# A change to a kernel

A Trainium2 kernel in raw Bass. Each change is traced through the code before it is run; then its result is given, and at the end why.

## The inputs

From the reference program:

~~~python
kernel_name = 'mk_macaron_d1_jaxref_r8_d4f7f5'
_drawn_inputs = setup_inputs
def setup_inputs(seed: int=0):
    np.random.seed(seed)
    _w = jnp.asarray
    def _L0_attn_setup():
        import jax, jax.numpy as jnp
        import numpy as np
        import math
        N_HEADS = 16
        def _rope_cache(seq_len, head_dim, dtype):
            half = head_dim // 2
            inv_freq = 1.0 / 10000.0 ** (jnp.arange(half, dtype=jnp.float32) / half)
            t = jnp.arange(seq_len, dtype=jnp.float32)
            freqs = jnp.einsum('t,f->tf', t, inv_freq)
            cos = jnp.repeat(jnp.cos(freqs), 2, axis=-1).astype(dtype)
            sin = jnp.repeat(jnp.sin(freqs), 2, axis=-1).astype(dtype)
            return (cos, sin)
        def _rotate_half(x):
            x1 = x[..., ::2]
            x2 = x[..., 1::2]
            return jnp.stack((-x2, x1), axis=-1).reshape(x.shape)
        key = jax.random.key(seed)
        ks = jax.random.split(key, 5)
        B, T, D = (2, 256, 256)
        s = 1.0 / math.sqrt(D)
        return {'x': jax.random.normal(ks[0], (B, T, D), dtype=jnp.float32), 'Wq': jax.random.normal(ks[1], (D, D), dtype=jnp.float32) * s, 'Wk': jax.random.normal(ks[2], (D, D), dtype=jnp.float32) * s, 'Wv': jax.random.normal(ks[3], (D, D), dtype=jnp.float32) * s, 'Wo': jax.random.normal(ks[4], (D, D), dtype=jnp.float32) * s}
    _L0_attn_in = _L0_attn_setup()
    def _L0_ffn_setup():
        import jax, jax.numpy as jnp
        import numpy as np
        HIDDEN = 256
        INTER = 704
        B, S = (2, 256)
        def _ternary(key, shape):
            return jax.random.randint(key, shape, -1, 2).astype(jnp.float32)
        key = jax.random.key(seed)
        ks = jax.random.split(key, 7)
        x = jax.random.normal(ks[0], (B, S, HIDDEN), dtype=jnp.float32)
        gate_w = _ternary(ks[1], (INTER, HIDDEN))
        up_w = _ternary(ks[2], (INTER, HIDDEN))
        down_w = _ternary(ks[3], (HIDDEN, INTER))
        gate_s = jax.random.uniform(ks[4], (INTER,), minval=0.01, maxval=0.1, dtype=jnp.float32)
        up_s = jax.random.uniform(ks[5], (INTER,), minval=0.01, maxval=0.1, dtype=jnp.float32)
        down_s = jax.random.uniform(ks[6], (HIDDEN,), minval=0.01, maxval=0.1, dtype=jnp.float32)
        return {'x': x, 'gate_w': gate_w, 'up_w': up_w, 'down_w': down_w, 'gate_s': gate_s, 'up_s': up_s, 'down_s': down_s}
    _L0_ffn_in = _L0_ffn_setup()
    _d = {'L0_attn_x': _L0_attn_in['x'], 'L0_attn_Wq': _L0_attn_in['Wq'], 'L0_attn_Wk': _L0_attn_in['Wk'], 'L0_attn_Wv': _L0_attn_in['Wv'], 'L0_attn_Wo': _L0_attn_in['Wo'], 'L0_ffn_gate_w': _L0_ffn_in['gate_w'], 'L0_ffn_up_w': _L0_ffn_in['up_w'], 'L0_ffn_down_w': _L0_ffn_in['down_w'], 'L0_ffn_gate_s': _L0_ffn_in['gate_s'], 'L0_ffn_up_s': _L0_ffn_in['up_s'], 'L0_ffn_down_s': _L0_ffn_in['down_s']}
    _x0 = _d['L0_attn_x']
    _d['L0_attn_x'] = jax.random.normal(jax.random.fold_in(jax.random.key(seed), 1), (4, 1024, 256), dtype=_x0.dtype)
    del _x0
    return _d
def setup_inputs(seed=0):
    import zlib
    import numpy as np
    out = dict(_drawn_inputs(seed))
    spreads = {}
    factors = {}
    for name, (base, spread) in spreads.items():
        noise = np.random.default_rng([zlib.crc32(name.encode()), seed]).standard_normal(out[name].shape)
        drawn = base * np.exp(spread * noise) if base else spread * noise
        out[name] = jnp.asarray(drawn.astype(out[name].dtype))
    for name, factor in factors.items():
        out[name] = (out[name] * factor).astype(out[name].dtype)
    return out
~~~

## The kernel

This version passes the check below. Parts that the changes do not touch are left out, as marked.

~~~python
from contextlib import ExitStack
import numpy as np
import concourse.bass as bass
from concourse import mybir
from concourse.alu_op_type import AluOpType as ALU
F32 = mybir.dt.float32
F32R = mybir.dt.float32r
BF16 = mybir.dt.bfloat16
ACT = mybir.ActivationFunctionType
AX = mybir.AxisListType.X
P = 128
B, T, D = 4, 1024, 256
H, HD = 16, 16
INTER = 704
NT = B * T // P
BT = T // P
NI = 6
GUW = 2 * INTER
NG = 4
LAG = 1
CUT = 8
FEW = 0, 7
XTB = 5, 6
DNB = 0, 7
EPS = 1e-5
BIG = 1e30
class Sem:
    def __init__(self, handle):
        self.handle = handle
        self.n = 0
class Queue:
    def __init__(self):
        self.ops = []
        self.seen = {}
    def wait(self, *toks):
        for tok in toks:
            if tok is None:
                continue
            sem, val = tok
            if self.seen.get(sem, 0) < val:
                self.seen[sem] = val
                self.ops.append((None, sem, val))
    def do(self, fn, sem=None, by=1, general=False):
        self.ops.append((fn, sem, by) if not general else (fn, sem, by, True))
        if sem is not None:
            sem.n += by
            return (sem, sem.n)
        return None
    def mark(self):
        return len(self.ops)
    def play(self, eng, a=0, z=None, general=True):
        for op in self.ops[a:z]:
            fn, sem, val = op[:3]
            if len(op) == 4 and not general:
                continue
            if fn is None:
                eng.wait_ge(sem.handle, val)
            else:
                ins = fn()
                if sem is not None:
                    ins.then_inc(sem.handle, val)
class Ring:
    def __init__(self, bufs):
        self.bufs = bufs
        self.free = [[] for _ in bufs]
        self.at = -1
    def take(self):
        self.at = (self.at + 1) % len(self.bufs)
        return self.at, self.bufs[self.at], self.free[self.at]
def macaron(nc, x_in, wgu, wd, wqkv, wo, gsc, usc, dsc, ident_in, cos_in, sin_in, strip_in, out):
    ctx = ExitStack()
    with ctx:
        mem_base = 16512
        cursor = [mem_base]
        def place(name, shape, dt=F32, at=None):
            size = int(np.prod(shape[1:])) * (2 if dt == BF16 else 4)
            off = cursor[0] if at is None else at
            t = nc.alloc_sbuf_tensor_at(name, list(shape), dt, offset=off)
            if at is None:
                cursor[0] = (off + size + 31) // 32 * 32
                assert cursor[0] <= 229344, (name, cursor[0])
            return t
        sems = {}
        def sem(name):
            if name not in sems:
                sems[name] = Sem(ctx.enter_context(nc.semaphore(name)))
            return sems[name]
        PE, DVE, ACTE, POOL, SP = Queue(), Queue(), Queue(), Queue(), Queue()
        tn, ve, sc, gp = nc.tensor, nc.vector, nc.scalar, nc.gpsimd
        psum = ctx.enter_context(nc.psum_tensor("psum", [P, 8, 512], F32))
        X = place("X", [P, NT, D])
        IDT = place("IDT", [P, P])
        COS = place("COS", [P, BT, HD])
        SIN = place("SIN", [P, BT, HD])
        STRIP = place("STRIP", [P, 512])
        DS = place("DS", [P, D])
        GS = place("GS", [P, NI])
        US = place("US", [P, NI])
        NH = place("NH", [P, 4])
        ONE = place("ONE", [P, 1])
        FL = place("FL", [P, 4])
        FS = place("FS", [1, 1])
        FLAG = place("FLAG", [1, 2], mybir.dt.int32)
        WQH = place("WQH", [P, 2, 768], F32R)
        WQL = place("WQL", [P, 2, 768], F32R)
        WOH = place("WOH", [P, 2, D], F32R)
        WOL = place("WOL", [P, 2, D], F32R)
        raw1 = cursor[0]
        R = [place(f"R{i}", [P, BT, 2, 64]) for i in range(4)]
        V = [place("V0", [P, BT, 288])]
        XNA = place("XNa", [P, 2, D])
        LH = [place("LH", [P, 2, 2, P], F32R)]
        LL = [place("LL", [P, 2, 2, P], F32R)]
# ... lines 114 to 119 left out
        Q = [place("Q0", [P, 2, T], F32R)]
        K = [place("K0", [P, 2, 2, T], F32R)]
# ... lines 122 to 130 left out
        PT = [place(f"PT{i}", [P, 4, 512]) for i in range(3)]
        on0 = cursor[0]
        ON = [place(f"ON{i}", [P, BT, D]) for i in range(2)]
        os0 = cursor[0]
        OS = place("OS", [P, 512])
        nm_at = cursor[0]
        NMT = Ring([place("NMT", [8, 512], F32R)])
        NP = [place(f"NP{i}", [P, 2, 8, 4]) for i in range(2)]
        NM = [place(f"NM{i}", [P, 2, 4, 4, 2], F32R) for i in range(2)]
        RC = place("RC", [P, 16])
        ST = place("STa", [P, 2, 6])
        MV = place("MVa", [P, 2, 2])
        VE = place("VEa", [P, 2])
        RS = place("RSa", [P, 2])
        STF = place("STf", [P, 4, 6])
        MVF = place("MVf", [P, 4, 2])
        VEF = place("VEf", [P, 4])
        RSF = place("RSf", [P, 4])
        def f32(ap):
            return ap.bitcast(F32)
        def barrier():
            toks = [(s, s.n) for s in sems.values() if s.n]
            for q in (PE, DVE, ACTE, POOL, SP):
                q.wait(*toks)
        def load(name, dst, src):
            return SP.do(lambda: nc.sync.dma_start(dst, src), sem(name), 16)
        xsrc = x_in.rearrange("b (t p) d -> p (b t) d", p=P)
        xdst = out.rearrange("b (t p) d -> p (b t) d", p=P)
        xtok = [None] * NT
        psfree = [[] for _ in range(8)]
        def banks(*ids):
            r = Ring([psum[:, i, :] for i in ids])
            r.free = [psfree[i] for i in ids]
            return r
        def release(free, *toks):
            free[:] = [t for t in toks if t is not None]
        def layernorm_stats(tiles, ST, MV, VE, RS, free, tag):
            n = len(tiles)
            DVE.wait(*free)
            for i, t in enumerate(tiles):
                DVE.wait(xtok[t])
                a = DVE.do(lambda i=i, t=t: ve.bn_stats(ST[:, i, :], X[:, t, :]), sem("dve_bn" + tag))
# ... lines 173 to 176 left out
            v = DVE.do(lambda: ve.tensor_scalar(VE[:, 0:n], MV[:, 0:n, 1], EPS, None, ALU.add), sem("dve_var" + tag))
            POOL.wait(v, nh_tok)
            return POOL.do(lambda: gp.tensor_tensor(RS[:, 0:n], VE[:, 0:n], NH[:, 0:n], ALU.pow), sem("pool_rstd" + tag))
        def normalise(i, t, XN, MV, RS, rstd, tag):
            DVE.wait(rstd)
            return DVE.do(lambda: ve.tensor_scalar(XN[:, i, :], X[:, t, :], MV[:, i, 0:1], RS[:, i:i + 1],
                                                   ALU.subtract, ALU.mult), sem("dve_xn" + tag))
        POOL.do(lambda: gp.memset(ONE[:, :], 1.0), sem("pool_const"))
        nh_tok = POOL.do(lambda: gp.memset(NH[:, :], -0.5), sem("pool_const"))
        marks, flag_tok, raw_read, over = [], [], [], {}
        def flag_of_parts(WGL, WDL, wgl_tok, wdl_tok):
            DVE.wait(*wgl_tok)
            DVE.do(lambda: ve.tensor_reduce(out=FL[:, 0:1], in_=f32(WGL[:, :, :]), axis=mybir.AxisListType.XY, op=ALU.max,
                                            apply_absolute_value=True), sem("dve_flag"))
            DVE.wait(*wdl_tok)
            d = DVE.do(lambda: ve.tensor_reduce(out=FL[:, 1:2], in_=f32(WDL[:, :, :]), axis=mybir.AxisListType.XY,
                                                op=ALU.max, apply_absolute_value=True), sem("dve_flag"))
            DVE.wait(d)
            flag_tok.append(DVE.do(lambda: ve.tensor_scalar(FL[:, 2:4], FL[:, 0:2], 0.0, None, ALU.not_equal),
                                   sem("dve_flag")))
        def flag_of_all():
            PE.wait(flag_tok[0], nh_tok)
            bank, free = psum[:, 0, :], psfree[0]
            PE.wait(*free)
            t = PE.do(lambda: tn.matmul(bank[0:1, 0:2], ONE[:, 0:1], FL[:, 2:4], start=True, stop=True), sem("pe_flag"))
            DVE.wait(t)
            d = DVE.do(lambda: ve.tensor_reduce(out=FS[0:1, 0:1], in_=bank[0:1, 0:2], axis=AX, op=ALU.add), sem("dve_flag"))
            release(free, d)
            DVE.wait(d)
            flag_tok.append(DVE.do(lambda: ve.tensor_copy(FLAG[0:1, 0:1], FS[0:1, 0:1]), sem("dve_flag")))
        def ffn(ph):
            tag = f"_f{ph}"
            here = [None]
            def lay(name, shape, dt=F32, at=None):
                if at is not None:
                    here[0] = at
                size = int(np.prod(shape[1:])) * 4
                t = place(name + tag, shape, dt, at=here[0])
                here[0] += size
                return t
            first = ph == 1
            RG = lay("RG", [P, 2, GUW], at=raw1)
            if first:
                RD = lay("RD", [P, NI, D])
                RQ = lay("RQ", [P, 2, 768])
                RO = lay("RO", [P, 2, D])
                assert here[0] <= rot
                WGH = lay("WGH", [P, 2, GUW], F32R, at=q1)
                at = dict(WGL=None, XH=(gsplit, on0), HH=(qk0, pt0), G=rest1, WDL=on0 + 8192)
            else:
                WGH = lay("WGH", [P, 2, GUW], F32R)
                RD = lay("RD", [P, NI, D], at=rest1)
                at = dict(WGL=qk0, XN=rot, XH=(on0, gsplit), HH=(pt0, vk1), G=q1, T2=os0)
            WGL = lay("WGL", [P, 2, GUW], F32R, at=at["WGL"])
            WDH = lay("WDH", [P, NI, D], F32R)
            if not first:
                WDL = lay("WDL", [P, NI, D], F32R)
            XN = lay("XN", [P, 4, D], at=at.get("XN"))
            assert not first or here[0] <= gsplit
            XH, XL, HH, HL = [], [], [], []
            for i in range(2):
                XH.append(lay(f"XH{i}", [P, 2, 512], F32R, at=at["XH"][i]))
                XL.append(lay(f"XL{i}", [P, 2, 512], F32R))
                HH.append(lay(f"HH{i}", [P, NI, 512], F32R, at=at["HH"][i]))
                HL.append(lay(f"HL{i}", [P, NI, 512], F32R))
            G = [lay(f"G{i}", [P, 512], at=None if i else at["G"]) for i in range(2)]
            HF = [lay(f"HF{i}", [P, 512]) for i in range(2)]
            if first:
                WDL = lay("WDL", [P, NI, D], F32R, at=at["WDL"])
            T2 = [lay(f"T2{i}", [P, 2, D], at=None if i else at.get("T2")) for i in range(2)]
            assert not first or here[0] <= nm_at
            G, HF, T2 = Ring(G), Ring(HF), Ring(T2)
            ST, MV, VE, RS = STF, MVF, VEF, RSF
            xt = banks(*XTB)
            gu = banks(1, 2, 3, 4)
            dn = banks(*DNB)
            need = (lambda name: []) if first else (lambda name: over[name]())
            wg_cols = [(0, 384), (384, 768), (768, 1152), (1152, GUW)]
            wd_rows = [(0, 3), (3, NI)]
            tk = {"id": None, "sc": None, "ds": None}
            rg_tok, rd_tok, wgh_tok, wgl_tok, wdh_tok, wdl_tok = {}, {}, {}, {}, {}, {}
            def load_gate_up():
                src = wgu.rearrange("(k p) n -> p k n", p=P)
                SP.wait(*need("RG"))
                for i, (a, z) in enumerate(wg_cols):
                    rg_tok[i] = load(f"dma_rg{i}" + tag, RG[:, :, a:z], src[:, :, a:z])
            def load_down():
                src = wd.rearrange("(k p) n -> p k n", p=P)
                SP.wait(*need("RD"))
                for i, (a, z) in enumerate(wd_rows):
                    rd_tok[i] = load(f"dma_rd{i}" + tag, RD[:, a:z, :], src[:, a:z, :])
            def loads():
                def load_x(c):
                    tok = load(f"dma_x{c}", X[:, 4 * c:4 * c + 4, :], xsrc[:, 4 * c:4 * c + 4, :])
                    for t in range(4 * c, 4 * c + 4):
                        xtok[t] = tok
                for t in range(4):
                    xtok[t] = load(f"dma_x0{t}", X[:, t, :], xsrc[:, t, :])
                tk["id"] = ACTE.do(lambda: nc.scalar.dma_start(IDT[:, :], ident_in), sem("dma_id"), 16)
                load_gate_up()
                load("dma_sc", GS[:, :], gsc)
                tk["sc"] = load("dma_sc", US[:, :], usc)
                load_x(1)
                load_down()
                tk["ds"] = load("dma_ds", DS[:, :], dsc.unsqueeze(0).broadcast_to([P, D]))
                for c in range(2, 8):
                    load_x(c)
                tk["rq"] = load("dma_rq", RQ[:, :, :], wqkv.rearrange("(k p) n -> p k n", p=P))
                tk["ro"] = load("dma_ro", RO[:, :, :], wo.rearrange("(k p) n -> p k n", p=P))
                load("dma_tab", COS[:, :, :], cos_in)
                load("dma_tab", SIN[:, :, :], sin_in)
                load("dma_tab", STRIP[:, :], strip_in)
            def split(dst_h, dst_l, raw, tok, name):
                if first:
                    ACTE.wait(tok)
                    h = ACTE.do(lambda: sc.activation(dst_h, raw, ACT.Copy), sem("act_wh" + name))
                else:
                    DVE.wait(tok, *need("QK0"))
                    h = DVE.do(lambda: ve.tensor_copy(dst_h, raw), sem("dve_wh" + name))
                POOL.wait(h, *need("QK0"))
                return h, POOL.do(lambda: gp.tensor_tensor(dst_l, raw, f32(dst_h), ALU.subtract), sem("pool_wl" + name))
            def split_gate_up(i):
                c = slice(*wg_cols[i])
                wgh_tok[i], wgl_tok[i] = split(WGH[:, :, c], WGL[:, :, c], RG[:, :, c], rg_tok[i], tag)
            def split_down(i):
                c = slice(*wd_rows[i])
                wdh_tok[i], wdl_tok[i] = split(WDH[:, c, :], WDL[:, c, :], RD[:, c, :], rd_tok[i], tag)
            hz = {}
            def clear(i):
                DVE.wait(*need(f"HH{i}"))
                DVE.do(lambda: ve.memset(f32(HH[i][0:64, 5, :]), 0.0), sem("dve_hz" + tag))
                hz[i] = DVE.do(lambda: ve.memset(f32(HL[i][0:64, 5, :]), 0.0), sem("dve_hz" + tag))
            pe_xT = {}
            xh_tok, xl_tok = {}, {}
            gu_tok, dn_tok = {}, {}
            hl_tok, hh_tok = {}, {}
            st_free = []
            xn_tok = {}
            rstd = {}
            def ln_stats(c):
                rstd[c] = layernorm_stats(range(4 * c, 4 * c + 4), ST, MV, VE, RS, st_free, tag)
            def ln_norm(c, i):
                if i == 0:
                    DVE.wait(pe_xT.get((c - 1, 1)), *need("XN"))
                xn_tok[c, i] = normalise(i, 4 * c + i, XN, MV, RS, rstd[c], tag)
                if i == 3:
                    release(st_free, xn_tok[c, i])
            def transposes(c, kts=(0, 1)):
                PE.wait(tk["id"])
                for kt in kts:
                    _, bank, free = xt.take()
                    PE.wait(*free)
                    for i in range(4):
                        PE.wait(xn_tok[c, i])
                        tok = PE.do(lambda kt=kt, i=i, bank=bank: tn.transpose(
                            bank[:, i * P:(i + 1) * P], XN[:, i, kt * P:(kt + 1) * P], IDT[:, :]),
                            sem("pe_xT" + tag) if i == 3 else None)
                    pe_xT[c, kt] = tok
                    ACTE.wait(tok, gu_tok.get(c - 2), *need(f"XH{c % 2}"))
                    xh_tok[c, kt] = ACTE.do(lambda kt=kt, bank=bank: sc.activation(
                        XH[c % 2][:, kt, :], bank, ACT.Copy), sem("act_xh" + tag))
                    DVE.wait(xh_tok[c, kt], gu_tok.get(c - 2), *need(f"XH{c % 2}"))
                    xl_tok[c, kt] = DVE.do(lambda kt=kt, bank=bank: ve.tensor_tensor(
                        XL[c % 2][:, kt, :], bank, f32(XH[c % 2][:, kt, :]), ALU.subtract), sem("dve_xl" + tag))
                    release(free, xl_tok[c, kt])
            def up_matmuls(c, col, bank, free):
                part = next(i for i, (a, z) in enumerate(wg_cols) if a <= col < z)
                PE.wait(wgh_tok[part], wgl_tok[part], *free)
                parts = [(WGH, XH, 0, xh_tok), (WGL, XH, 0, xh_tok), (WGH, XL, 0, xl_tok),
                         (WGH, XH, 1, xh_tok), (WGL, XH, 1, xh_tok), (WGH, XL, 1, xl_tok)]
                for n, (w, x, kt, ready) in enumerate(parts):
                    PE.wait(ready[c, kt])
                    tok = PE.do(lambda kt=kt, w=w, x=x, n=n: tn.matmul(
                        bank, w[:, kt, col:col + P], x[c % 2][:, kt, :], start=(n == 0), stop=(n == 5)),
                        sem("pe_gu" + tag) if n == 5 else None, general=w is WGL)
                return tok
            def gate_up(c, i):
                _, gb, gfree = gu.take()
                gt = up_matmuls(c, 2 * P * i, gb, gfree)
                if i < 5:
                    _, ub, ufree = gu.take()
                    ut = up_matmuls(c, 2 * P * i + P, ub, ufree)
                    gp_, up_ = slice(0, P), slice(0, P)
                else:
                    ub, ut = gb, gt
                    gp_, up_ = slice(0, 64), slice(64, P)
                _, g, gf = G.take()
                _, hf, hfree = HF.take()
                ACTE.wait(gt, tk["sc"], *gf, *need("G"))
                a = ACTE.do(lambda: sc.activation(g[up_, :], gb[gp_, :], ACT.Silu, scale=GS[gp_, i:i + 1]),
                            sem("act_silu" + tag))
                if i < 5:
                    release(gfree, a)
                DVE.wait(a, ut, tk["sc"], *hfree, *need("G"))
                h = DVE.do(lambda: ve.scalar_tensor_tensor(hf[up_, :], ub[up_, :], US[up_, i:i + 1], g[up_, :],
                                                           ALU.mult, ALU.mult), sem("dve_h" + tag))
                release(ufree if i < 5 else gfree, h)
                release(gf, h)
                DVE.wait(h, hz[c % 2], dn_tok.get((c - 2, 1)), *need(f"HH{c % 2}"))
                hh_tok[c, i] = DVE.do(lambda: ve.tensor_copy(HH[c % 2][up_, i, :], hf[up_, :]), sem("dve_hh" + tag))
                q, en, name = (POOL, gp, "pool_hl") if i < 5 else (DVE, ve, "dve_hl")
                q.wait(hh_tok[c, i], hz[c % 2], dn_tok.get((c - 2, 1)), *need(f"HH{c % 2}"))
                hl_tok[c, i] = q.do(lambda: en.tensor_tensor(
                    HL[c % 2][up_, i, :], hf[up_, :], f32(HH[c % 2][up_, i, :]), ALU.subtract), sem(name + tag))
                release(hfree, hl_tok[c, i])
                if i == 5:
                    gu_tok[c] = ut
            def down(c, pr):
                _, bank, free = dn.take()
                PE.wait(*free)
                for tt in range(2):
                    n = 0
                    s = slice((2 * pr + tt) * P, (2 * pr + tt + 1) * P)
                    for i in range(NI):
                        for h, w, ready in ((HH, WDH, hh_tok), (HH, WDL, hh_tok), (HL, WDH, hl_tok)):
                            PE.wait(ready[c, i], wdl_tok[i // 3], wdh_tok[i // 3])
                            last = n == 17 and tt == 1
                            tok = PE.do(lambda tt=tt, i=i, h=h, w=w, n=n, s=s: tn.matmul(
                                bank[:, tt * D:(tt + 1) * D], h[c % 2][:, i, s], w[:, i, :],
                                start=(n == 0), stop=(n == 17)), sem("pe_dn" + tag) if last else None,
                                general=w is WDL)
                            n += 1
                dn_tok[c, pr] = tok
                _, t2, tfree = T2.take()
                DVE.wait(tok, tk["ds"], *tfree, *need("T2"))
                d = DVE.do(lambda: ve.scalar_tensor_tensor(
                    t2[:, :, :], bank.rearrange("p (a b) -> p a b", a=2), 0.5,
                    DS[:, :].unsqueeze(1).broadcast_to([P, 2, D]), ALU.mult, ALU.mult), sem("dve_t2" + tag))
                release(free, d)
                t = 4 * c + 2 * pr
                q, en, name = (DVE, ve, "dve_x") if (ph, c) == (2, 7) else (POOL, gp, "pool_x")
                q.wait(d, xn_tok[c, 3])
                a = q.do(lambda: en.tensor_tensor(X[:, t:t + 2, :], X[:, t:t + 2, :], t2[:, :, :], ALU.add),
                         sem(name + tag))
                release(tfree, a)
                xtok[t] = xtok[t + 1] = a
                if ph == 2:
                    SP.wait(a)
                    SP.do(lambda: nc.sync.dma_start(xdst[:, t:t + 2, :], X[:, t:t + 2, :]), sem("dma_out"), 16)
            def start():
                return [lambda: ln_stats(0), lambda: ln_norm(0, 0), lambda: ln_norm(0, 1), lambda: ln_norm(0, 2),
                        lambda: ln_norm(0, 3), lambda: transposes(0, (0,)), lambda: transposes(0, (1,))]
            def prepare():
                return ([lambda i=i: split_gate_up(i) for i in range(4)] + [lambda i=i: split_down(i) for i in range(2)])
            def main(beside):
                if not first:
                    marks.append(PE.mark())
                for c in range(8):
                    if first and c == 1:
                        PE.wait(flag_tok[1])
                        marks.append(PE.mark())
                    for i in range(NI):
                        if i == 0 and c < 2:
                            clear(c)
                        gate_up(c, i)
                        if c < 7 and i == 0:
                            ln_stats(c + 1)
                        if i in (1, 2):
                            if c < 7:
                                ln_norm(c + 1, 2 * i - 2)
                                ln_norm(c + 1, 2 * i - 1)
                            if c:
                                down(c - 1, i - 1)
                        if c < 7 and i in ((2, 3) if c else (3, 4)):
                            transposes(c + 1, (i - 2 if c else i - 3,))
                        if first and (c, i) == (0, 2):
                            flag_of_parts(WGL, WDL, list(wgl_tok.values()), list(wdl_tok.values()))
                        if first and (c, i) == (0, 4):
                            flag_of_all()
                        for f in beside.get((c, i), ()):
                            f()
                    if first and c == 1:
                        wq = split(WQH[:, :, :], WQL[:, :, :], RQ[:, :, :], tk["rq"], "_q")
                        wo_ = split(WOH[:, :, :], WOL[:, :, :], RO[:, :, :], tk["ro"], "_o")
                        raw_read.extend([*wgl_tok.values(), *wdl_tok.values(), wq[1], wo_[1]])
                down(7, 0)
                down(7, 1)
                marks.append(PE.mark())
            def last_reads():
                return dict(x0=[gu_tok[6]], x1=[gu_tok.get(7)], h0=[dn_tok[6, 1]], w=[gu_tok.get(7), dn_tok.get((7, 1))],
                            g=G.free[0] + G.free[1] + HF.free[0] + HF.free[1], t2=T2.free[0] + T2.free[1])
            return loads, load_gate_up, load_down, prepare, start, main, last_reads
        def attention():
# ... lines 460 to 465 left out
            def values_ones(i):
                POOL.wait(*raw_read)
                vone[i] = POOL.do(lambda: gp.memset(V[i][:, :, :], 1.0), sem("pool_ones"))
            def keys_zero(i, half):
                n = slice(512 * half, 512 * half + 512)
                ACTE.wait(tab, *qk_free[i, half])
                zero[i, half] = ACTE.do(lambda: sc.activation(
                    K[i][:, :, :, n], STRIP[:, :].unsqueeze(1).unsqueeze(1).broadcast_to([P, 2, 2, 512]), ACT.Copy,
                    scale=0.0), sem(f"act_kz{i}"))
            def keys_ones(i):
                rows = NMT.bufs[0]
                if i == 0:
                    one["rows"] = POOL.do(lambda: gp.memset(f32(rows[0:2, :]), 1.0), sem("pool_ones"))
                POOL.wait(one["rows"], zero[i, 0], zero[i, 1])
                src = f32(rows[0:2, :]).unsqueeze(1).broadcast_to([2, 2, 512])
                for hh in range(2):
                    for n in (slice(0, 512), slice(512, T)):
                        one[i] = POOL.do(lambda hh=hh, n=n, o=96 + 2 * hh: gp.dma_start(
                            f32(K[i][o:o + 2, :, hh, n]), src), sem(f"dma_one{i}"), 16)
                release(NMT.free[0], one[i])
# ... lines 486 to 493 left out
            def qkv_steps(b, pr):
# ... lines 495 to 497 left out
                def stats():
                    s["rstd"] = layernorm_stats(tiles, ST, MV, VE, RS, st_free, "_a")
                def norm():
                    DVE.wait(*xn_free)
                    for i, t in enumerate(tiles):
                        s["xn"] = normalise(i, t, XNA, MV, RS, s["rstd"], "_a")
                    release(st_free, s["xn"])
                def turn():
                    s["lh"] = lhs_parts(lambda i, kt: XNA[:, i, kt * P:(kt + 1) * P], s["xn"], xn_free)
                def qk(i):
# ... lines 508 to 521 left out
                    for g in range(NG):
                        POOL.wait(*r_read.get(NG * b + g - 6, []))
                    POOL.wait(d)
                    for g in range(NG):
                        dst = R[(NG * b + g) % 6][:, t, :, :].rearrange("p a (h d) -> p a h d", d=HD)
                        v1 = T1[:, :, :].rearrange("p (a h) d -> p a h d", a=2)[:, :, 4 * g:4 * g + 4, :]
                        v2 = T2A[:, :, :].rearrange("p (a h) d -> p a h d", a=2)[:, :, 4 * g:4 * g + 4, :]
                        for e in range(2):
                            e0, e1 = slice(8 * e, 8 * e + 8), slice(8 - 8 * e, 16 - 8 * e)
                            r = POOL.do(lambda dst=dst, v1=v1, v2=v2, e0=e0, e1=e1: gp.tensor_tensor(
                                dst[:, :, :, e0], v1[:, :, :, e0], v2[:, :, :, e1], ALU.add), sem("pool_r"))
                    release(t1_free, r)
                    r_tok[b, pr] = r
                def val():
                    k, hi, lo, lfree = s["lh"]
                    _, bank, free = use[0].take()
                    PE.wait(*free)
                    for i in range(2):
                        tok = product(bank[:, i * D:(i + 1) * D], i, 512, 256, k, hi, lo, WQH, WQL, wq_tok)
                    release(lfree, tok)
                    ACTE.wait(tok, vone[b % 2], *v_read.get(b - 2, []))
                    v_tok[b] = ACTE.do(lambda: sc.activation(
                        V[b % 2][:, 2 * pr:2 * pr + 2, 0:272].rearrange("p a (h n) -> p a h n", n=17)[:, :, :, 0:16],
                        bank.rearrange("p (a h n) -> p a h n", a=2, n=16), ACT.Copy), sem("act_v"))
                    release(free, v_tok[b])
                return [stats, norm, turn, lambda: qk(0), lambda: qk(1), val]
            def lhs_parts(src, ready, done):
                _, bank, free = use[0].take()
                k, _, lfree = lh.take()
                PE.wait(ready, *free)
                for kt in range(2):
                    for i in range(2):
                        last = kt == 1 and i == 1
                        o = (2 * kt + i) * P
                        tok = PE.do(lambda kt=kt, i=i, o=o: tn.transpose(bank[:, o:o + P], src(i, kt), IDT[:, :]),
                                    sem("pe_lT") if last else None)
                release(done, tok)
                b4 = bank.rearrange("p (k i n) -> p k i n", k=2, i=2)
                ACTE.wait(tok, *lfree)
                hi = ACTE.do(lambda: sc.activation(LH[k][:, :, :, :], b4, ACT.Copy), sem("act_lh"))
                DVE.wait(hi, *lfree)
                lo = DVE.do(lambda: ve.tensor_tensor(LL[k][:, :, :, :], b4, f32(LH[k][:, :, :, :]), ALU.subtract),
                            sem("dve_ll"))
                release(free, lo)
                return k, hi, lo, lfree
            def product(dst, i, col, n, k, hi, lo, wh, wl, wtok):
                m = 0
                PE.wait(*wtok)
                for kt in range(2):
                    for x, w, need in ((LH, wh, hi), (LL, wh, lo), (LH, wl, hi)):
                        PE.wait(need)
                        tok = PE.do(lambda kt=kt, x=x, w=w, m=m: tn.matmul(
                            dst, x[k][:, kt, i, :], w[:, kt, col:col + n], start=(m == 0), stop=(m == 5)),
                            sem("pe_proj") if m == 5 else None)
                        m += 1
                return tok
            def stack_steps(gr, half):
# ... lines 579 to 581 left out
                def turn():
                    _, bank, free = use[0].take()
                    PE.wait(r_tok[b, 2 * half], r_tok[b, 2 * half + 1], *free)
                    for i in range(4):
                        src = R[gr % 6][:, 4 * half + i, :, :].rearrange("p a n -> p (a n)")
                        tok = PE.do(lambda i=i, src=src: tn.transpose(bank[:, i * P:(i + 1) * P], src, IDT[:, :]),
                                    sem("pe_zT") if i == 3 else None)
                    r_read.setdefault(gr, []).append(tok)
                    ACTE.wait(tok, *g_read)
                    hi = ACTE.do(lambda: sc.activation(GH[:, :], bank, ACT.Copy), sem("act_gh"))
                    DVE.wait(hi, *g_read)
                    lo = DVE.do(lambda: ve.tensor_tensor(GL[:, :], bank, f32(GH[:, :]), ALU.subtract), sem("dve_gl"))
                    release(free, lo)
                    s["parts"] = hi, lo
                def move():
                    n = slice(512 * half, 512 * half + 512)
                    q, k = Q[gr % 2], K[gr % 2]
                    todo_q, todo_k = [], []
                    for slot, (qs, ks) in enumerate(((GH, GH), (GH, GL), (GL, GH))):
                        for p in range(2):
                            o = 32 * slot
                            todo_q.append((q[o:o + 32, p, n], qs[32 * p:32 * p + 32, :]))
                            for hh in range(2):
                                i, o = 64 + 32 * p + 16 * hh, 32 * slot + 16 * hh
                                todo_k.append((k[o:o + 16, p, hh, n], ks[i:i + 16, :]))
                    toks = []
                    for queue, eng, part, ds in ((SP, nc.sync, todo_q, sem(f"dma_q{half}")),
                                                 (SP, nc.sync, todo_k[:CUT], sem(f"dma_k{half}")),
                                                 (POOL, nc.gpsimd, todo_k[CUT:], sem(f"dma_kp{half}"))):
                        queue.wait(*s["parts"], zero[gr % 2, half], *qk_free[gr % 2, half])
                        tok = None
                        for dst, src in part:
# ... lines 614 to 689 left out
            def units(gr):
                return [(gr, c2, j) for c2 in range(2) for j in range(4 * c2 + 4)]
            def expo_steps(u):
# ... lines 693 to 700 left out
                def head(h):
# ... lines 702 to 711 left out
                    if h == 3:
# ... lines 713 to 716 left out
                        if d >= 0:
                            POOL.wait(e)
                            e = POOL.do(lambda: gp.affine_select(
                                out=PT[k][:, :, 0:P], in_=PT[k][:, :, 0:P], compare_op=ALU.is_ge, fill=0.0, base=0,
# ... lines 721 to 772 left out
                def turn():
                    dst = []
                    s["lh"] = lhs_parts(lambda i, kt: ON[b % 2][:, t + i, kt * P:(kt + 1) * P], on_tok[b], dst)
                    release(on_free[b % 2], *dst)
# ... lines 777 to 793 left out
            def spread(steps, a, z):
                return [(a + (z - a) * (i + 0.5) / len(steps), f) for i, f in enumerate(steps)]
            def spread_by(steps, a, z):
                whole, at, plan = sum(n for n, _ in steps), 0, []
                for n, f in steps:
                    plan.append((a + (z - a) * (at + n / 2) / whole, f))
                    at += n
                return plan
# ... lines 802 to 832 left out
            over.update(
                RG=lambda: [t for g in range(12, 16) for t in r_read[g]] + v_read[2],
                RD=lambda: r_read[10] + r_read[11],
                QK0=lambda: qk_free[0, 0] + qk_free[0, 1],
                XN=lambda: t1_free,
                XH0=lambda: on_free[0],
                XH1=lambda: g_free[0] + g_free[1],
                G=lambda: qk_free[1, 0] + qk_free[1, 1],
# ... lines 841 to 843 left out
            def first_queries(read):
                turn, move = stack_steps(0, 0)
                turn1, move1 = stack_steps(0, 1)
                def take_over():
                    for half in range(2):
                        g_free[half].extend(read()["x0"])
                        qk_free[0, half].extend(read()["h0"])
                    keys_zero(0, 0)
                return [take_over, turn, lambda: (move(), keys_zero(0, 1)), turn1, move1, lambda: keys_ones(0)]
            def run(read):
                for half in range(2):
                    qk_free[1, half].extend(read["w"])
                for k in range(len(PT)):
                    pt_free[k].extend(read["w"])
                on_free[0].extend(read["x1"])
# ... lines 859 to 868 left out
                keys_ones(1)
                POOL.wait(*read["w"])
                values_ones(1)
                for n, (_, f) in enumerate(tiles):
                    f()
                    if n in (5, 10, 14):
# ... lines 875 to 889 left out
            def tail():
                out = [lambda: divide(4 * NG - 1, 1)]
                for pr in range(4):
                    out += oproj_steps(B - 1, pr)
                return out
            pend = []
            def groups():
                for gr in range(4 * NG):
# ... lines 898 to 901 left out
                    at = 0
                    for n, u in enumerate(us):
                        for h, step in enumerate(expo_steps(u)):
                            step()
                            now = (sum(room[:n]) + room[n] * (h + 1) / 4) / sum(room)
                            while at < len(plan) and plan[at][0] < now:
                                plan[at][1]()
                                at += 1
                            if h == 1 and len(pend) > LAG:
                                weigh(pend.pop(0))
                    assert at == len(plan)
                while pend:
                    weigh(pend.pop(0))
# ... lines 915 to 920 left out
        for f in first[:5] + weights[:1] + first[5:] + weights[1:]:
            f()
        places = [(c, i) for c in range(3, 8) for i in range(NI)]
        steps = [lambda: values_ones(0)] + [f for pr in range(4) for f in qkv_steps(0, pr)]
        beside = {at: [f] for at, f in zip(places, steps)}
# ... lines 926 to 928 left out
        run(reads1())
        main2({at: [f] for at, f in zip([(c, i) for c in range(2) for i in range(NI)], tail())})
        SP.wait((sem("dma_out"), sem("dma_out").n))
        block = ctx.enter_context(nc.Block())
        @block.sync
        def _(eng):
            SP.play(eng)
        @block.gpsimd
        def _(eng):
            POOL.play(eng)
        @block.scalar
        def _(eng):
            ACTE.play(eng)
        @block.vector
        def _(eng):
            DVE.play(eng)
        @block.tensor
        def _(eng):
            PE.play(eng, 0, marks[0])
            flag = nc.tensor.alloc_register("general")
            nc.tensor.reg_load(flag, FLAG[0:1, 0:1])
            for a, z, after in ((marks[0], marks[1], marks[2]), (marks[2], marks[3], None)):
                with nc.tensor.If_ne(flag, 0):
                    PE.play(eng, a, z, general=True)
                with nc.tensor.Else():
                    PE.play(eng, a, z, general=False)
                if after is not None:
                    PE.play(eng, z, after)
def rope_tables():
    half = HD // 2
    inv = (np.float32(1.0) / np.power(np.float32(10000.0), np.arange(half, dtype=np.float32) / np.float32(half)))
    fr = np.arange(T, dtype=np.float32)[:, None] * inv.astype(np.float32)[None, :]
    c, s = np.cos(fr).astype(np.float32), np.sin(fr).astype(np.float32)
    cos = np.concatenate([c, c], axis=1).reshape(BT, P, HD).transpose(1, 0, 2)
    sin = np.concatenate([s, -s], axis=1).reshape(BT, P, HD).transpose(1, 0, 2)
    return np.ascontiguousarray(cos), np.ascontiguousarray(sin)
def kernel(**inputs):
    import concourse.bacc as bacc
    from concourse.bass_utils import run_bass_kernel_spmd as run
    a = {k.replace("L0_", ""): np.asarray(v) for k, v in inputs.items()}
    order = np.concatenate([np.arange(0, HD, 2), np.arange(1, HD, 2)])
    heads = (np.arange(H)[:, None] * HD + order[None, :]).ravel()
    gt, ut = a["ffn_gate_w"].T, a["ffn_up_w"].T
    cols = []
    for i in range(5):
        cols += [gt[:, i * P:(i + 1) * P], ut[:, i * P:(i + 1) * P]]
    cols += [gt[:, 640:704], ut[:, 640:704]]
    dt_ = a["ffn_down_w"].T
    wd = np.zeros((NI * P, D), np.float32)
    wd[0:640] = dt_[0:640]
    wd[704:768] = dt_[640:704]
    gs = np.zeros((P, NI), np.float32)
    us = np.zeros((P, NI), np.float32)
    gs[:, 0:5] = a["ffn_gate_s"][0:640].reshape(5, P).T
    us[:, 0:5] = a["ffn_up_s"][0:640].reshape(5, P).T
    gs[0:64, 5] = a["ffn_gate_s"][640:704]
    us[64:128, 5] = a["ffn_up_s"][640:704]
    cos, sin = rope_tables()
    q, k = np.arange(P)[:, None], np.arange(P)[None, :]
    strip = np.zeros((P, 512), np.float32)
    strip[:, 384:512] = np.where(k > q, np.float32(-BIG), np.float32(0.0))
    arrays = {
        "x": a["attn_x"],
        "wgu": np.concatenate(cols, axis=1),
        "wd": wd,
        "wqkv": np.concatenate([a["attn_Wq"][heads].T, a["attn_Wk"][heads].T, a["attn_Wv"].T], axis=1),
        "wo": a["attn_Wo"].T,
        "gs": gs,
        "us": us,
        "ds": a["ffn_down_s"],
        "ident": np.eye(P, dtype=np.float32),
        "cos": cos,
        "sin": sin,
        "strip": strip,
    }
    arrays = {n: np.ascontiguousarray(v) for n, v in arrays.items()}
    nc = bacc.Bacc("TRN2", target_bir_lowering=False, num_devices=1)
    args = [nc.dram_tensor(n, v.shape, mybir.dt.from_np(v.dtype), kind="ExternalInput").ap() for n, v in arrays.items()]
    out = nc.dram_tensor("out", (B, T, D), F32, kind="ExternalOutput").ap()
# ... lines 1008 to 1011 left out
~~~

## The check

Each version is built for the chip and then run in the instruction-level simulator with its race detector on. The run must end, and the outputs must be finite and agree with the reference within bounds. A version can fail by a data race, a semaphore race, a deadlock, NaN or inf, wrong values, a read of memory that it has not written, or a refusal by the build. The simulator fills memory that was never written with NaN and refuses most reads of bytes that still belong to an earlier tile.

## Change 1, to the kernel above

~~~diff
--- before.py
+++ after.py
@@ -238,7 +238,7 @@
                 XH.append(lay(f"XH{i}", [P, 2, 512], F32R, at=at["XH"][i]))
                 XL.append(lay(f"XL{i}", [P, 2, 512], F32R))
                 HH.append(lay(f"HH{i}", [P, NI, 512], F32R, at=at["HH"][i]))
-                HL.append(lay(f"HL{i}", [P, NI, 512], F32R))
+                HL.append(lay(f"HL{i}", [P, NI - 1, 512], F32R))
             G = [lay(f"G{i}", [P, 512], at=None if i else at["G"]) for i in range(2)]
             HF = [lay(f"HF{i}", [P, 512]) for i in range(2)]
             if first:
@@ -301,11 +301,6 @@
             def split_down(i):
                 c = slice(*wd_rows[i])
                 wdh_tok[i], wdl_tok[i] = split(WDH[:, c, :], WDL[:, c, :], RD[:, c, :], rd_tok[i], tag)
-            hz = {}
-            def clear(i):
-                DVE.wait(*need(f"HH{i}"))
-                DVE.do(lambda: ve.memset(f32(HH[i][0:64, 5, :]), 0.0), sem("dve_hz" + tag))
-                hz[i] = DVE.do(lambda: ve.memset(f32(HL[i][0:64, 5, :]), 0.0), sem("dve_hz" + tag))
             pe_xT = {}
             xh_tok, xl_tok = {}, {}
             gu_tok, dn_tok = {}, {}
@@ -372,30 +367,31 @@
                                                            ALU.mult, ALU.mult), sem("dve_h" + tag))
                 release(ufree if i < 5 else gfree, h)
                 release(gf, h)
-                DVE.wait(h, hz[c % 2], dn_tok.get((c - 2, 1)), *need(f"HH{c % 2}"))
+                DVE.wait(h, dn_tok.get((c - 2, 1)), *need(f"HH{c % 2}"))
                 hh_tok[c, i] = DVE.do(lambda: ve.tensor_copy(HH[c % 2][up_, i, :], hf[up_, :]), sem("dve_hh" + tag))
-                q, en, name = (POOL, gp, "pool_hl") if i < 5 else (DVE, ve, "dve_hl")
-                q.wait(hh_tok[c, i], hz[c % 2], dn_tok.get((c - 2, 1)), *need(f"HH{c % 2}"))
+                q, en, name = (POOL, gp, "pool_hl") if i < 5 and (c, i) not in ((7, 3), (7, 4)) else (DVE, ve, "dve_hl")
+                dst = HL[c % 2][:, i, :] if i < 5 else HH[c % 2][0:64, 5, :]
+                q.wait(hh_tok[c, i], dn_tok.get((c - 2, 1)), *need(f"HH{c % 2}"))
                 hl_tok[c, i] = q.do(lambda: en.tensor_tensor(
-                    HL[c % 2][up_, i, :], hf[up_, :], f32(HH[c % 2][up_, i, :]), ALU.subtract), sem(name + tag))
+                    dst, hf[up_, :], f32(HH[c % 2][up_, i, :]), ALU.subtract), sem(name + tag))
                 release(hfree, hl_tok[c, i])
                 if i == 5:
                     gu_tok[c] = ut
             def down(c, pr):
                 _, bank, free = dn.take()
                 PE.wait(*free)
+                parts = []
+                for i in range(NI):
+                    parts += [(HH, WDH, i, hh_tok), (HH, WDL, i, hh_tok), (HL, WDH, i, hl_tok)]
+                parts = [parts[-2], *parts[:-3], parts[-3]]
                 for tt in range(2):
-                    n = 0
                     s = slice((2 * pr + tt) * P, (2 * pr + tt + 1) * P)
-                    for i in range(NI):
-                        for h, w, ready in ((HH, WDH, hh_tok), (HH, WDL, hh_tok), (HL, WDH, hl_tok)):
-                            PE.wait(ready[c, i], wdl_tok[i // 3], wdh_tok[i // 3])
-                            last = n == 17 and tt == 1
-                            tok = PE.do(lambda tt=tt, i=i, h=h, w=w, n=n, s=s: tn.matmul(
-                                bank[:, tt * D:(tt + 1) * D], h[c % 2][:, i, s], w[:, i, :],
-                                start=(n == 0), stop=(n == 17)), sem("pe_dn" + tag) if last else None,
-                                general=w is WDL)
-                            n += 1
+                    for n, (h, w, i, ready) in enumerate(parts):
+                        PE.wait(ready[c, i], hl_tok[c, 5] if i == 5 else None, wdl_tok[i // 3], wdh_tok[i // 3])
+                        last = n == len(parts) - 1
+                        tok = PE.do(lambda tt=tt, i=i, h=h, w=w, n=n, s=s, last=last: tn.matmul(
+                            bank[:, tt * D:(tt + 1) * D], h[c % 2][:, i, s], w[:, i, :], start=(n == 0), stop=last),
+                            sem("pe_dn" + tag) if last and tt else None, general=w is WDL)
                 dn_tok[c, pr] = tok
                 _, t2, tfree = T2.take()
                 DVE.wait(tok, tk["ds"], *tfree, *need("T2"))
@@ -426,8 +422,6 @@
                         PE.wait(flag_tok[1])
                         marks.append(PE.mark())
                     for i in range(NI):
-                        if i == 0 and c < 2:
-                            clear(c)
                         gate_up(c, i)
                         if c < 7 and i == 0:
                             ln_stats(c + 1)
@@ -976,7 +970,7 @@
     dt_ = a["ffn_down_w"].T
     wd = np.zeros((NI * P, D), np.float32)
     wd[0:640] = dt_[0:640]
-    wd[704:768] = dt_[640:704]
+    wd[640:704] = wd[704:768] = dt_[640:704]
     gs = np.zeros((P, NI), np.float32)
     us = np.zeros((P, NI), np.float32)
     gs[:, 0:5] = a["ffn_gate_s"][0:640].reshape(5, P).T
~~~

### Trace

**Step 1. The hunks in order.**
- `HL{i}` shrinks from NI to NI−1 blocks of 512 F32R, which is 2048 bytes less per partition.
- `hz` and `clear` are removed: the two memsets of `HH`/`HL[i][0:64, 5, :]`, their waits, and the semaphore `dve_hz`.
- `gate_up`: the waits on `hz` go. `(7,3)` and `(7,4)` move from POOL to DVE (`dve_hl`). For i = 5 the low part is written to `HH[c % 2][0:64, 5, :]`.
- `down`: the 18 products become a list `parts`, rearranged. `start`, `stop` and the semaphore follow the new index n. PSUM banks 0 and 7.
- `main`: the calls of `clear` go.
- Host: rows 640:704 of `wd` are filled as well as rows 704:768.

**Step 2. Does a later buffer move when HL shrinks?**
`lay` advances `here[0]`. After HL0 comes XH1, with `at=at["XH"][1]`. After HL1 comes G0, with `at=at["G"]`. Both have explicit addresses in both phases, so nothing moves and space only falls. The highest index into HL must be 4. In `gate_up`, `dst = HL[c % 2][:, i, :] if i < 5`. In `down` the only i = 5 HL entry is `parts[-1]`, which is checked in step 4.

**Step 3. Who writes HH[0:64, 5, :] now, and is it ordered?**
For i = 5, `up_ = slice(64, P)`, so `tensor_copy` writes rows 64..127 and `tensor_tensor` writes rows 0..63 of block 5. The inputs are `hf[64:128]` and `HH[64:128, 5]`, which start in the same quadrant, so the Trainium skill's hazard of two SBUF inputs in different quadrants is not met. There are 64 output rows, and the engine is DVE.

The write waits on `hh_tok[c, i]`, on `dn_tok.get((c - 2, 1))` and on `need(HH..)`. `need(HH..)` is the wait the removed block carried, and `dn_tok` is the reader's release. For c = 0 and 1 the `dn_tok` is None and the buffer is fresh; in phase 2 `need` covers it. Every row of block 5 is therefore written before PE reads it, since PE waits on `ready[c, i]` and on `hl_tok[c, 5] if i == 5`. This place holds.

For (7,3) and (7,4), `dst` is `HL[1][:, i, :]` on DVE, after `hh_tok` and `dn_tok[5, 1]`. `hl_tok` carries `dve_hl`, and only DVE increments that semaphore. This closes too.

**Step 4. What is the order of `parts`?**
The list before rearranging has 18 entries. Indices 0..14 are i = 0..4 in threes. Index 15 is (HH, WDH, 5), 16 is (HH, WDL, 5) and 17 is (HL, WDH, 5).

`parts = [parts[-2], *parts[:-3], parts[-3]]` gives entry 16, then 0..14, then 15: 17 entries. Entry 17 is dropped, so HL block 5 is never read.

Algebra: HH block 5 holds low parts in rows 0..63 and high parts in rows 64..127, and WDH holds the same 64 weight rows in both halves. (HH, WDH, 5) gives high·WDH + low·WDH, and (HH, WDL, 5) gives (high + low)·WDL. The sum is right when all 17 products run.

**Step 5. Do all 17 run?**
The new first entry n = 0 is (HH, WDL, 5). Its call has `start=(n == 0)`, which is True, and `general=w is WDL`, which is also True. In `do`, `general` makes a four-element op. In `play`, `if len(op) == 4 and not general: continue` skips such an op. So when the PE plays with `general=False`, the only matmul of the group with `start=True` is skipped. In the old code n = 0 was (HH, WDH, 0), which is not general, and `start` survived.

**Step 6. Is `general=False` the branch taken with these inputs?**
The weights come from `randint(key, shape, -1, 2)`: values −1, 0 and 1. The F32R copy of those is exact, so WGL and WDL are all zeros. `flag_of_parts` takes the maximum magnitude of each, which is 0, and `not_equal 0.0` gives 0 and 0. The matmul with ONE and the sum give 0, so FLAG is 0. `If_ne(flag, 0)` fails and `Else` plays `general=False`. The extra rows in `wd` are ternary as well.

Which `down` calls lie in the conditional ranges? `marks[0]` is taken at c == 1 before `gate_up`, and the first `down` is `down(0, 0)` at c = 1, i = 1. `marks[1]` comes after `down(7, 1)`. The second FFN's `down` calls lie between `marks[2]` and `marks[3]`. So every `down` of both FFNs is played without its start.

**Step 7. What do the banks then hold?**
With the flag at 0, each half runs n = 2, 4, 5, … up to (HH, WDH, 5). Skipping the WDL entries leaves eleven matmuls, all with `start` False. `dn` is the ring of banks 0 and 7: `down(0,0)` takes bank 0, `down(0,1)` bank 7, `down(1,0)` bank 0 again, `down(1,1)` bank 7 again.

The Trainium skill's PSUM page says a matmul without the first flag adds where the written bit is set and overwrites where it is clear, and that Vector reads and writes leave the bits alone. After `down(0,0)` wrote all 512 columns of bank 0 over 128 partitions, those bits are set. XTB is (5, 6) and `gu` uses 1..4, so in phase 1 no other matmul clears bank 0 or 7 after `flag_of_all`, which precedes `down(0,0)`.

`down(1,0)` therefore adds chunk 1's product onto chunk 0's, and the same happens in bank 7. By `down(7, pr)`, eight chunks are summed. `dve_t2` scales that sum into X, a finite but wrong residual for most tokens.

**Step 8. Could the first use show another symptom?**
The first use of bank 7 follows no visible matmul there. If its bits start clear, the first product overwrites and is right. If they start set over unwritten PSUM, NaN could come first. In bank 0 the flag matmul wrote `bank[0:1, 0:2]`, and by the skill's quadrant rule its bits cover 32 partitions of columns 0 and 1, where partitions 1..31 may be unwritten. How the simulator represents these starting bits is not settled by the printed lines. The accumulation of step 7 holds under any of these.

**Step 9. Ordering and hang.**
The last op n = 16 is not general and carries `pe_dn` for tt = 1, so `dn_tok` is still met in both branches. Waits have three elements and always play. No hang arises, and `release(free, d)` still orders the bank's reuse.

**Step 10. Forecast.**
The deciding fault is the start flag placed on a product that the zero-flag branch skips. It is met on every schedule from `down(1,0)` on. Finite wrong values are the likeliest result; NaN or an unwritten read at the first use of a bank is a lesser possibility.

Verdict before the run: it gives wrong values (chance of passing: 3 in 100).

### Result

The version read memory that it had not written, or went out of bounds.

~~~text
RuntimeError: Attempt to read data for psum tensor psum (id: 1) accessed memory that's partially uninitialized
~~~

## Trying a fix

Steps 5 and 8 found this fault: the `Else` branch skips the only product with `start`. The message names `psum` (id 1) and a partially uninitialized read, but no bank or instruction. A repair must put a `WDH` product at both ends; the last carries `stop` and `pe_dn`.

~~~diff
--- before.py
+++ after.py
@@ -384,5 +384,5 @@
                 for i in range(NI):
                     parts += [(HH, WDH, i, hh_tok), (HH, WDL, i, hh_tok), (HL, WDH, i, hl_tok)]
-                parts = [parts[-2], *parts[:-3], parts[-3]]
+                parts = [*parts[:-3], parts[-2], parts[-3]]
                 for tt in range(2):
                     s = slice((2 * pr + tt) * P, (2 * pr + tt + 1) * P)
~~~

Now n = 0 is (HH, WDH, 0) and n = 16 is (HH, WDH, 5), neither of them general. Both branches therefore keep `start`, `stop` and `pe_dn`, and the same 17 products remain. Block 5 is read last, after its waits on `hh_tok` and `hl_tok`. The error may have hidden a race in the low-part write into `HH`, or in a left-out line, but the traced waits cover the former, so a pass is likely. Chance of passing: 90 in 100.

The patched version passed the check.

The pass confirms that a played product at the head of `parts` cures the fault, since the failing version already had a played one at its end; the patched version was not run on a chip. The skipped `start` is found in steps 5 and 6; step 8 only weighs its symptom. Which instruction read the memory stays unproven. "must put a `WDH` product at both ends" is too strong, since exempting n = 0 from `general` would also keep `start`. Only the placing of block 5's `WDL` product first is given up.

## Why change 1 failed

The Trainium skill's PSUM page decides the case: a matmul without the first flag accumulates where the written bit is set. Before the change, the (HH, WDH, 0) product, played in both branches, cleared those bits first. By the printed lines a chip would be harmed too: `down(1, 0)` would add onto chunk 0 in bank 0 (not run).

The trace in hindsight. Steps 5 and 6 found the cause. Step 8 then reached a right place but did not use it. It is true that the printed lines do not settle all the starting bits, but by the quadrant rule that step 8 itself cites, the flag matmul sets the bits of columns 0 and 1 on partitions 0 to 31. In the printed lines only `bank[0:1, 0:2]` is written in bank 0 before `down(0, 0)`, and the check states that a read of never-written memory fails the version. Step 10 ranked the later accumulation at `down(1, 0)` above the first accumulating matmul, which comes a chunk earlier; the run ended on an unwritten read, which step 10 had called the lesser possibility.

Step 7 also misnames which products play. "n = 2, 4, 5, …" includes n = 2 and n = 5, which are WDL entries and are skipped. The played ones are n = 1, 3, 4, 6, 7, 9, 10, 12, 13, 15 and 16. The total of eleven is right.

Its claim that in phase 1 no other matmul clears bank 0 or 7 is not supported. The printed `places` starts at c = 3, and the products of `qkv_steps`, with `start=(m == 0)`, take banks from `use[0]`, which is not printed, and the FFN's own rings `xt`, `gu` and `dn` already account for all eight banks. So the sum of eight chunks is not shown; by the printed `places`, `down(1, 0)`, at c = 2, comes before those steps, though lines 926 to 928 are left out.

Steps 2, 3, 4 and 9 agree with the code on their main points, and the patched version keeps the changes they cover, apart from the order of `parts`.

To carry over. When some matmuls of an accumulation group can be skipped at run time, check for every branch that the first one played carries `start`, unless the bank's written bits are already cleared or its data zeroed for the group. Then forecast from the first use of the bank, asking which bytes were written before it, and only after that from its later reuse.
